# A change to a kernel

A Trainium2 kernel in raw Bass. Each change is traced through the code before it is run; then its result is given, and at the end why.

## The inputs

From the reference program:

~~~python
kernel_name = 'mk_vit_tower_d2_tok_img768_r4_0a89f5'
~~~

The reference program's inputs, by name, type and shape:

~~~text
x: float32 [8, 64, 112, 112]
L0_tok_W: float32 [192, 576]
L0_tok_b: float32 [192]
L0_attn_W_qkv: float32 [192, 576]
L0_attn_W_proj: float32 [192, 192]
L0_attn_b_proj: float32 [192]
L0_attn_temp: float32 [8, 1, 1]
L0_ffn_fc1_w: float32 [768, 192]
L0_ffn_fc1_b: float32 [768]
L0_ffn_fc2_w: float32 [192, 768]
L0_ffn_fc2_b: float32 [192]
L0_ffn_gate_pair: float32 [6, 2, 192]
L0_ffn_atom_in_w: float32 [5, 768, 192]
L0_ffn_atom_in_b: float32 [5, 768]
L0_ffn_atom_out_w: float32 [5, 192, 768]
L0_ffn_atom_out_b: float32 [5, 192]
L0_ffn_balance_bias: float32 [6, 2]
L1_attn_Wq: float32 [192, 192]
L1_attn_Wk: float32 [192, 192]
L1_attn_Wv: float32 [192, 192]
L1_attn_Wu: float32 [192, 192]
L1_attn_Wg: float32 [36, 192]
L1_attn_Wo: float32 [192, 192]
L1_attn_prior_mu: float32 [1, 1, 12, 16]
L1_attn_prior_log_tau: float32 [1, 1, 12, 1]
L1_ffn_ln_w: float32 [192]
L1_ffn_w_router: float32 [192, 16]
L1_ffn_wi: float32 [16, 192, 768]
L1_ffn_wo: float32 [16, 768, 192]
~~~

## The kernel

This version passes the check below. Parts that the changes do not touch are left out, as marked.

~~~python
from contextlib import ExitStack
import numpy as np
import concourse.bass as bass
from concourse import mybir
ALU = mybir.AluOpType
ACT = mybir.ActivationFunctionType
AX = mybir.AxisListType
F32 = mybir.dt.float32
U32 = mybir.dt.uint32
B, CIN, IMG = 8, 64, 112
D = 192
DH = D // 2
OUTW = IMG // 2
T = 2 * OUTW
L = OUTW * OUTW
NC = L // T
NQ = NC // 4
# ... lines 18 to 20 left out
F = 768
FT = F // 128
HL, HD = 12, 16
HP = 32
NCLS, NAT = 6, 5
CP = 32
E, CAP = 16, 64
EP = 32
RN, SD, MEAN, PROB = D, D + 1, D + 2, D + 3
# ... lines 30 to 37 left out
XR_AT = 6528
# ... lines 39 to 69 left out
class Steps:
    def __init__(self, sem, names):
        self.sem, self.names, self.at = sem, names.split(), 0
    def mark(self, instruction, name):
        assert self.names[self.at % len(self.names)] == name, (name, self.names, self.at)
        instruction.then_inc(self.sem, 1)
        self.at += 1
    def value(self, done, name):
        return done * len(self.names) + self.names.index(name) + 1
def build_tower(nc, xin, packed, out, rows, wi, wo_e, nb=B):
    where, total = pack_columns()
    ctx = ExitStack()
    with ctx:
        def sb(name, shape, dt=F32):
            return ctx.enter_context(nc.sbuf_tensor(name, shape, dt))
        def sem(name):
            return ctx.enter_context(nc.semaphore(name))
        W = sb("W", [128, where["atom_out"][1]])
        PS = ctx.enter_context(nc.psum_tensor("PS", [128, 8, 512], F32))
        def w(name):
            p, at, n = where[name]
            return W[0:p, at:at + n]
        def bank(k, p, n):
            return PS[0:p, k, 0:n]
        def spread(ap, axis, n):
            ap = ap.unsqueeze(axis)
            shape = list(ap.shape)
            shape[axis] = n
            return ap.broadcast_to(shape)
# ... lines 99 to 102 left out
        ident, tri, ones, zeros = w("ident"), w("tri"), w("ones"), w("zeros")
# ... lines 104 to 106 left out
        U = sb("U", [128, STAGE_COLUMNS])
        atom_out = U[:, PIECE_AT:PIECE_AT + PIECE * D].rearrange("p (k n) -> p k n", k=PIECE)
        top = {}
        def stage(name, shape):
            n = int(np.prod(shape[1:]))
            group = next(g for g, names in GROUPS.items() if name in names.split())
            at = top.setdefault(group, STARTS.get(group, 0))
            top[group] = at + n
            assert top[group] <= STAGE_COLUMNS, name
            flat = U[0:shape[0], at:at + n]
            letters = "abcd"[:len(shape) - 1]
            return flat.rearrange(f"p ({' '.join(letters)}) -> p {' '.join(letters)}",
                                  **dict(zip(letters, shape[1:])))
# ... lines 120 to 124 left out
        xg = sb("xg", [T, 4, D])
# ... lines 126 to 141 left out
        t1sb = stage("t1sb", [DH, 2, D])
        mix = stage("mix", [DH, 2, D])
        hid = stage("hid", [128, FT, 4, T])
# ... lines 145 to 150 stand in the diff
        cext = sb("cext", [NCLS, 2])
        cflag = sb("cflag", [NCLS, 2])
        cdiag = sb("cdiag", [NCLS, 2, NCLS])
        cflagb = sb("cflagb", [128, 2 * NCLS])
# ... lines 155 to 161 stand in the diff
        GU = D + 2 * HL
        ug = stage("ug", [T, 4, GU])
        usum = stage("usum", [T, 4, D])
        uprod = stage("uprod", [T, 4, D])
# ... lines 166 to 194 left out
        xR = U[0:DH, XR_AT:XR_AT + 2 * 4 * T].rearrange("p (k c t) -> p k c t", k=2, c=4)
        osq = U[0:T, o3_at + 3 * HL * 3 * HD:o3_at + 3 * HL * 3 * HD + 2 * D].rearrange("p (c n) -> p c n", c=2)
        lg = stage("lg", [T, E, NC])
        onehot = stage("onehot", [T, E, NC])
        prio = stage("prio", [T, E, NC])
# ... lines 200 to 204 left out
        posx = sb("posx", [T, NC])
# ... lines 206 to 227 left out
        S = {n: sem(n) for n in (
            "held packed_in atoms_in piece_in x_in0 x_in1 leads_given slots_kept "
            "conv_done conv_out xg_ready gram_read xh_ready turned xt_ready mix_done bias_in att_rsum h1_ready "
            "fc1_done gelu_done patches_done h2_ready ug_done ug_out gates_kept before_kept us_done uprod_done s_kept "
            "qk_done v_done rope_done qk_ready v_out squared rn_ready c_ready v3_ready kt_done qt_done kt_out qt_out "
            "s_done s_out st_done st_out o_done o_out osum_ready osq_out ovar osd_out oln_ready "
# ... lines 234 to 236 left out
        dA = Steps(sem("vector_conv"), "stat agg keep rstd nbias")
        aA = Steps(sem("scalar_conv"), "sd")
        dB = Steps(sem("vector_mix"), "g0 g1 g2 gk pk pq rnorm rqt l0 l1 l2 rowm rsum att t1 mix")
        pB = Steps(sem("tensor_mix"), "mirror gw qk t1 mix")
        aB = Steps(sem("scalar_mix"), "norm exp")
# ... lines 242 to 249 stand in the diff
        dR3 = Steps(sem("vector_rstd3"), "class stat agg rstd0 rstd nbias")
        aR3 = Steps(sem("scalar_sd3"), "sd0 sd")
        dG = Steps(sem("vector_sums"), "max maxT diag shift scan0 scan1 excl sum eps einv al be0 be ga0 ga1 ga")
        pG = Steps(sem("tensor_sums"), "maxT max sums")
        aG = Steps(sem("scalar_sums"), "exp gates state0")
        dH = Steps(sem("vector_squares"), "ss0 ss1")
        dN = Steps(sem("vector_norms"), "nmax0 nrec0 nmax1 nrec1")
        dL = Steps(sem("vector_head_norm"), "rec0 rec1")
        dT = Steps(sem("vector_stats4"), "stat agg keep")
        lF = Steps(sem("pool_running"), "zero")
        lK = Steps(sem("pool_weights"), "k00 k10 k20 k01 k11 k21 q0 q1 q2")
        lA = Steps(sem("pool_sums"), "a0 a1")
        dI = Steps(sem("vector_rms"), "mean sq ms rn keep")
        dQ = Steps(sem("vector_rstd4"), "one_sd rstd")
        aQ = Steps(sem("scalar_sd4"), "sd")
        aI = Steps(sem("scalar_rms"), "rms")
        dR = Steps(sem("vector_route"), "scale max shift eq first lowest onehot psum prob prs keepp scan excl prio "
                                        "under keep pz pos posx")
        aR = Steps(sem("scalar_route"), "exp")
        pR = Steps(sem("tensor_route"), "sums")
        dS = Steps(sem("vector_setup"), "vsum vmean vmid pad state sel xcT slots gsq gss nmax nrec gate router tau taumu s0 s1 s2 invt")
        aS = Steps(sem("scalar_setup"), "gnorm tau")
        dM = Steps(sem("vector_indices"), "zero empty gather minus1")
# ... lines 273 to 283 left out
        def hold(eng):
            eng.sem_inc(S["held"], 1)
# ... lines 286 to 291 left out
        def _(sp):
# ... lines 293 to 319 left out
            def kept(b):
                sp.wait_ge(dR.sem, dR.value(b, "keepp"))
                hold(sp)
                sp.wait_ge(S["x_kept"], NQ * b + NQ + 1)
                hold(sp)
            def kept_and_stored(b, first, end):
                with sp.Fori(first, end) as i:
                    keep_rows(b, i)
                    store(b, i)
# ... lines 329 to 334 left out
            sp.wait_ge(pE.sem, pE.value(0, "out0"))
            load_piece(1)
            with sp.Fori(0, nb - 1) as b:
                with sp.Fori(0, NQ) as i:
# ... lines 339 to 348 stand in the diff
                sp.dma_start(w1[s], wi[bass.ds(e, 1)].rearrange("a p (k n) -> p (a k) n", k=2))\
                    .then_inc(S[f"w1_in{s}"], 16)
                sp.dma_start(w2[s], wo_e[bass.ds(e, 1)].rearrange("a p (k n) -> p (a k) n", k=FT))\
                    .then_inc(S[f"w2_in{s}"], 16)
            sp.wait_ge(S["h2_ready"], 2 * NQ * nb + 2)
# ... lines 354 to 361 left out
        def _(pe):
            mm, tr = nc.tensor.matmul, nc.tensor.transpose
# ... lines 364 to 382 left out
            def fill(b, i):
                g = b * NQ + i
                pe.wait_ge(S["slots_kept"], g + 1)
                for c in range(4):
                    pe.wait_ge(S["pick_ready"], 4 * g + c + 1)
                    mm(PS[:, 6, 2 * D:2 * D + E], pick[:, c, :],
                       one(onehot[:, :, bass.ds(4 * i + c, 1)].rearrange("p e c -> p c e")),
                       start=c == 0, stop=c == 3, skip_group_check=True).then_inc(S["slots_done"], 1)
# ... lines 391 to 425 left out
            def chain_mirror(b):
                pe.wait_ge(dB.sem, dB.value(b, "g1"))
                pB.mark(tr(bank(2, DH, DH), gram[:, 0, DH:D], ident[0:DH, 0:DH]), "mirror")
            def chain_products(b):
                pe.wait_ge(dB.sem, dB.value(b, "g2"))
# ... lines 431 to 436 left out
            def chain_logits(b):
                pe.wait_ge(dB.sem, dB.value(b, "pq"))
# ... lines 439 to 449 left out
            def chain_projected(b):
                pe.wait_ge(dB.sem, dB.value(b, "att"))
# ... lines 452 to 455 left out
            def chain_mixing(b):
                pe.wait_ge(dB.sem, dB.value(b, "t1"))
# ... lines 458 to 462 left out
            def router_turn(b, n, p, bk, x):
                pe.wait_ge(S["rt_xh"], 2 * (b * NQ + n) + p + 1)
                for j in range(2):
                    for k in range(2):
                        t = tr(PS[0:DH, bk, (2 * k + j) * T:(2 * k + j + 1) * T],
                               x[:, 2 * p + j, k * DH:(k + 1) * DH], ident[0:T, 0:T])
                t.then_inc(S["rt_turned"], 1)
            def router_logits(b, n, bk, x):
                pe.wait_ge(S["rt_xt"], 2 * (b * NQ + n) + 2)
                for c in range(4):
                    for k in range(2):
                        m = mm(PS[0:T, bk, 4 * T + c * E:4 * T + (c + 1) * E], x[:, k, c, :], halves["router"][:, k, 0:E],
                               start=k == 0, stop=k == 1)
# ... lines 476 to 484 stand in the diff
                    chain_products(b)
# ... lines 486 to 493 stand in the diff
                    for p in range(2):
                        pe.wait_ge(S["xt_ready"], 2 * q + p + 3)
                        pe.wait_ge(S["h1_ready"], 2 * g + p + 1)
# ... lines 497 to 520 stand in the diff
                               ident[0:NCLS, 0:NCLS])
                    pE.mark(m, "turned")
# ... lines 523 to 532 left out
                def class_back():
                    pe.wait_ge(aE.sem, aE.value(b, "hidT"))
                    for t in range(8):
                        p = 128 if t < 6 else 96
                        m = tr(PS[:, 4 + t // 4, (t % 4) * 128:(t % 4) * 128 + p],
                               chT[0:p, t // 4, (t % 4) * 128:(t % 4 + 1) * 128], ident[0:p, 0:p])
# ... lines 539 to 551 stand in the diff
                    for t in range(first, end):
                        j = t % 4
# ... lines 554 to 564 stand in the diff
                            m = mm(PS[:, 2 + f % 4, 0:4 * T], halves["fc1"][:, k, f * 128:(f + 1) * 128],
                                   xT[:, k, :, :].rearrange("p c t -> p (c t)"), start=k == 0, stop=k == 1)
                        m.then_inc(S["fc1_done"], 1)
                def turn_next(i):
                    for p in range(2):
                        turn(b * (TPASS * NQ) + NQ + i + 1, p)
                def fc2_of(i):
                    g = b * NQ + i
                    pe.wait_ge(S["gelu_done"], FT * g + FT)
                    for p in range(2):
                        pe.wait_ge(S["h2_ready"], 2 * g + p + 1)
                        if p == 0:
                            pe.wait_ge(S["h1_ready"], 2 * NQ * b + 2 * NQ + 2)
                        for j in range(2):
                            for k in range(FT):
# ... lines 580 to 623 stand in the diff
                    for p in range(2):
                        pe.wait_ge(S["xt_ready"], 2 * q + p + 3)
# ... lines 626 to 638 left out
            def back(b, more):
# ... lines 640 to 852 left out
            with pe.Fori(0, nb - 1) as b:
                back(b, more=True)
                front(b + 1, after=b)
# ... lines 856 to 865 stand in the diff
                pe.wait_ge(S["moe_x"], e + 1)
                for n in range(4):
# ... lines 868 to 903 left out
        def _(act):
# ... lines 905 to 919 left out
            def residual(b, i):
                for p in range(2):
                    act.wait_ge(S["res_ready"], 2 * (b * NQ + i) + p + 1)
                    for c in (2 * p, 2 * p + 1):
                        row = one(ch(h, i, c))
                        m = A(hs[:, c, :], row[:, 0:D], ACT.Identity, scale=row[:, SD:SD + 1],
                              bias=row[:, MEAN:MEAN + 1])
# ... lines 927 to 935 left out
            def router_rows(b, n, x):
                act.wait_ge(S["rt_xh"], 2 * (b * NQ + n) + 2)
                hold(act)
                A(ch(hx, n, 0, 4), x[:, :, :], ACT.Copy).then_inc(S["x_kept"], 1)
            def router_turned(b, n, p, bk, to):
                act.wait_ge(S["rt_turned"], 2 * (b * NQ + n) + p + 1)
                A(to[:, :, 2 * p:2 * p + 2, :], bank(bk, DH, 4 * T).rearrange("p (k c t) -> p k c t", k=2, c=2),
                  ACT.Copy).then_inc(S["rt_xt"], 1)
            def router_kept(b, n, bk):
                act.wait_ge(S["lg_done"], b * NQ + n + 1)
                hold(act)
                A(lg[:, :, bass.ds(4 * n, 4)].rearrange("p e c -> p c e"),
                  PS[0:T, bk, 4 * T:4 * T + 4 * E].rearrange("p (c e) -> p c e", c=4), ACT.Copy)\
# ... lines 949 to 958 stand in the diff
                act.wait_ge(pB.sem, pB.value(b, "qk"))
                aB.mark(A(norm0[:, :], bank(3, DH, D + 2), ACT.Sqrt), "norm")
            def chain_exp(b):
                act.wait_ge(dB.sem, dB.value(b, "rowm"))
# ... lines 963 to 965 left out
            def route_exp(b):
                act.wait_ge(dR.sem, dR.value(b, "shift"))
                aR.mark(A(rtmp[:, :, :], rtmp[:, :, :], ACT.Exp), "exp")
            def front(b, after=None):
# ... lines 970 to 972 left out
                def first_normal(i, p):
# ... lines 974 to 976 left out
                    for c in (2 * p, 2 * p + 1):
                        m = A(xh[:, c, :], one(ch(hc, i, c)), ACT.Identity, scale=ch(rs[0], i, c),
                              bias=ch(nbias0, i, c))
                    m.then_inc(S["xh_ready"], 1)
                act.wait_ge(dA.sem, dA.value(b * NQ + NQ - 1, "nbias"))
                if after is not None:
                    act.wait_ge(S["rt_turned"], 2 * NQ * b - 2)
                    act.wait_ge(S["x_kept"], NQ * b)
# ... lines 985 to 990 left out
                        first_normal(i + 1, p)
                for i in range(NQ - 1):
# ... lines 993 to 1010 stand in the diff
                    g = b * NQ + i
                    act.wait_ge(S["patches_done"], 2 * g + 2)
                    for f in range(FT):
                        act.wait_ge(S["fc1_done"], FT * g + f + 1)
                        A(hid[:, f, :, :].rearrange("p c t -> p (c t)"), PS[:, 2 + f % 4, 0:4 * T], ACT.Gelu,
                          bias=w("fc1_b")[:, f:f + 1]).then_inc(S["gelu_done"], 1)
                def turned_next(i):
                    xt_out(b * (TPASS * NQ) + NQ + i + 1)
                    left(i)
                def left(i):
# ... lines 1021 to 1029 stand in the diff
                aE.mark(A(chT[96:128, 1, 0:256], PS[96:128, 5, 0:256], ACT.Copy), "hidT")
                act.wait_ge(dE.sem, dE.value(b, "sum"))
# ... lines 1032 to 1043 stand in the diff
                left(NQ - 1)
                act.wait_ge(dR3.sem, dR3.value(b, "agg"))
# ... lines 1046 to 1069 left out
            def back(b, more):
# ... lines 1071 to 1078 left out
                def normal(i, behind=None):
                    q = b * (TPASS * NQ) + 3 * NQ + i
                    if behind is not None:
                        act.wait_ge(S["rt_turned"], 2 * (b * NQ + behind) + 2)
                        act.wait_ge(S["x_kept"], b * NQ + behind + 2)
                        hold(act)
                    for p in range(2):
                        act.wait_ge(S["turned"], 2 * q + p + 1)
                        hold(act)
                        for c in (2 * p, 2 * p + 1):
                            m = A(xh[:, c, :], one(ch(hx, i, c)), ACT.Identity, scale=ch(rs[2], i, c),
                                  bias=ch(nbias, i, c))
# ... lines 1091 to 1210 left out
            with act.Fori(0, nb - 1) as b:
                back(b, more=True)
                front(b + 1, after=b)
# ... lines 1214 to 1220 stand in the diff
            def rows_turned(e):
                act.wait_ge(S["moe_turned"], e + 1)
# ... lines 1223 to 1237 left out
        def _(dve):
            tt, ts, stt = nc.vector.tensor_tensor, nc.vector.tensor_scalar, nc.vector.scalar_tensor_tensor
            red, cp = nc.vector.tensor_reduce, nc.vector.tensor_copy
            def settle(steps, done, name):
                dve.wait_ge(steps.sem, steps.value(done, name))
# ... lines 1243 to 1308 left out
            def picks(b, i):
                for c in range(4):
                    dve.wait_ge(S["slots_done"], 4 * (b * NQ + i) + c + 1)
                    ts(pick[:, c, :], w("iota128"), ch(posx, i, c),
                       w("tokid")[:, bass.ds(b * NC + 4 * i + c, 1)], ALU.is_equal, ALU.mult)\
                        .then_inc(S["pick_ready"], 1)
# ... lines 1315 to 1324 left out
            def slots_sum(b):
                pair = slots[:, bass.ds(b // 2, 1), :].rearrange("p a e -> p (a e)")
                tt(pair, pair, PS[:, 6, 2 * D:2 * D + E], ALU.add).then_inc(S["slots_kept"], 1)
# ... lines 1328 to 1342 left out
            def conv_stage():
                with dve.Fori(0, NQ) as i:
                    for p in range(2):
                        dve.wait_ge(S["conv_done"], 2 * i + p + 3)
                        tt(ch(hc, i, 2 * p, 2), bank(4 + p, T, 2 * D).rearrange("p (c n) -> p c n", c=2),
                           spread(w("tok_b"), 1, 2), ALU.add).then_inc(S["conv_out"], 1)
# ... lines 1349 to 1387 left out
            def chain_mixing(b):
                dve.wait_ge(pB.sem, pB.value(b, "mix"))
                dB.mark(cp(mix[:, :, :], bank(3, DH, 2 * D).rearrange("p (k n) -> p k n", k=2)), "mix")
            def router_scale(b, n):
                dve.wait_ge(aQ.sem, aQ.value(b * NQ + n, "sd"))
                hold(dve)
                dQ.mark(ts(ch(h, n, 0, 4)[:, :, SD], ch(rs[3], n, 0, 4), 1.0, None, ALU.add), "one_sd")
                dQ.mark(nc.vector.reciprocal(ch(rs[3], n, 0, 4), ch(rs[3], n, 0, 4)), "rstd")
            def router_pair(b, n, p, x):
                if p == 0:
                    settle(dQ, b * NQ + n, "rstd")
                hold(dve)
                for c in (2 * p, 2 * p + 1):
                    m = ts(x[:, c, :], one(ch(hx, n, c)), one(ch(mv[3], n, c)[:, :, 0:1]), ch(rs[3], n, c),
# ... lines 1402 to 1411 stand in the diff
                dI.mark(tt(rn[:, :], rn[:, :], mv[3][:, :, 1], ALU.mult), "ms")
            def last_rms(b):
# ... lines 1414 to 1417 left out
            def route_choice(b):
                dve.wait_ge(S["lg_out"], NQ * b + NQ + 1)
                by_chunk = lg[:, :, :].rearrange("p e c -> p c e")
                dR.mark(tt(lg[:, :, :], lg[:, :, :], spread(rn[:, :], 1, E), ALU.mult), "scale")
                settle(dR, b, "scale")
                dR.mark(red(rmax[:, :], by_chunk, AX.X, ALU.max), "max")
                settle(dR, b, "max")
                dR.mark(tt(rtmp[:, :, :], lg[:, :, :], spread(rmax[:, :], 1, E), ALU.subtract), "shift")
                dR.mark(tt(prio[:, :, :], lg[:, :, :], spread(rmax[:, :], 1, E), ALU.is_equal), "eq")
                settle(dR, b, "eq")
                dR.mark(stt(prio[:, :, :], prio[:, :, :], -1000.0, spread(w("iota128")[:, 0:E], 2, NC), ALU.mult, ALU.add),
                        "first")
                settle(dR, b, "first")
                dR.mark(red(posx[:, :], prio[:, :, :].rearrange("p e c -> p c e"), AX.X, ALU.min), "lowest")
                settle(dR, b, "lowest")
                dR.mark(tt(onehot[:, :, :], prio[:, :, :], spread(posx[:, :], 1, E), ALU.is_equal), "onehot")
            def route_prob(b):
                dve.wait_ge(aR.sem, aR.value(b, "exp"))
                dR.mark(red(prob[:, :], rtmp[:, :, :].rearrange("p e c -> p c e"), AX.X, ALU.add), "psum")
                settle(dR, b, "psum")
                dR.mark(nc.vector.reciprocal(prob[:, :], prob[:, :]), "prob")
                settle(dR, b, "prob")
                dR.mark(tt(prs[:, :], prob[:, :], rn[:, :], ALU.mult), "prs")
                dR.mark(cp(h[:, :, PROB], prob[:, :]), "keepp")
# ... lines 1442 to 1453 stand in the diff
                dR.mark(ts(flat[1], flat[0], CAP + 0.5, None, ALU.is_lt), "under")
                settle(dR, b, "under")
                dR.mark(tt(flat[2], flat[2], flat[1], ALU.mult), "keep")
                settle(dR, b, "keep")
                dR.mark(tt(flat[1], flat[0], flat[2], ALU.mult), "pz")
                settle(dR, b, "pz")
                dR.mark(red(posx[:, :], rtmp[:, :, :].rearrange("p e c -> p c e"), AX.X, ALU.add), "pos")
                settle(dR, b, "pos")
                dR.mark(ts(posx[:, :], posx[:, :], w("poff")[:, bass.ds(b, 1)], None, ALU.add), "posx")
                settle(dR, b, "posx")
            def front(b, after=None):
# ... lines 1465 to 1472 left out
                def mixed(i, prepare_next):
                    g = b * NQ + i
                    for p in range(2):
                        dve.wait_ge(S["bias_in"], 2 * NQ * b + i + 1)
                        dve.wait_ge(S["mix_done"], 2 * g + p + 3)
                        add_pair(i, p, 6 + p, x=hc, to=hc).then_inc(S["h1_ready"], 1)
                    prepare_next()
                    dve.wait_ge(S["h1_ready"], 2 * g + 4)
                    stats(dC, g, i, 1, x=hc)
                h_class = hc[0:NCLS, 0, :]
                def next_quad(i):
                    normalise(b * (TPASS * NQ) + NQ + i + 1, i + 1, 1, x=hc)
                def first_normal():
                    dve.wait_ge(S["h1_ready"], 2 * NQ * b + 2 * NQ + 2)
# ... lines 1487 to 1490 left out
                    dE.mark(ts(xc[:, :], h_class, mv[1][0:NCLS, 0, 0:1], rs[1][0:NCLS, 0:1], ALU.subtract, ALU.mult),
                            "xc")
# ... lines 1493 to 1516 stand in the diff
                            dve.wait_ge(S["rows_written"], 16 * (after * NQ + i) + 32)
                        for p in range(2):
# ... lines 1519 to 1542 stand in the diff
                    dE.mark(nc.vector.reciprocal(csum[:, 2:3], csum[:, 2:3]), "nrec")
                    settle(dE, b, "nrec")
                    dE.mark(stt(clog[:, :], csum[:, 0:2], csum[:, 2:3], w("bal"), ALU.mult, ALU.add), "log")
# ... lines 1546 to 1553 left out
                    dE.mark(ts(cext[:, 0:1], cext[:, 1:2], 1.0, None, ALU.add), "p1")
                    settle(dE, b, "p1")
# ... lines 1556 to 1573 stand in the diff
                        for t in range(2):
                            n = 2 * a + t
# ... lines 1576 to 1583 left out
                    def outs(half):
                        dve.wait_ge(pE.sem, pE.value(b, "out" if half else "out0"))
                        for j in range(4):
                            name = f"out{4 * half + j}"
# ... lines 1588 to 1602 stand in the diff
                    dR3.mark(nc.vector.bn_stats(bns[:, 0, :], h[:, 0, 0:D]), "stat")
                    settle(dR3, b, "stat")
                    hold(dve)
                    dR3.mark(nc.vector.bn_aggr(mv[2][:, 0, :], bns[:, 0, :]), "agg")
                    settle(dR3, b, "agg")
                    def second_normal():
                        dve.wait_ge(aR3.sem, aR3.value(b, "sd0"))
# ... lines 1610 to 1616 stand in the diff
                    dR3.mark(stt(nbias[:, :], mv[2][:, :, 0], -1.0, rs[2][:, :], ALU.mult, ALU.mult), "nbias")
                    if after is not None:
# ... lines 1619 to 1638 left out
            def back(b, more):
# ... lines 1640 to 1647 left out
                if more:
                    for p in range(2):
                        dve.wait_ge(S["conv_done"], 2 * NQ * (b + 1) + p + 3)
                        tt(hc[:, 2 * p:2 * p + 2, :], bank(p, T, 2 * D).rearrange("p (c n) -> p c n", c=2),
                           spread(w("tok_b"), 1, 2), ALU.add).then_inc(S["conv_out"], 1)
                dve.wait_ge(pG.sem, pG.value(b, "sums"))
                cumf = cum[:, :, :].rearrange("p (k h) c -> p k (h c)", k=2)
                for k in range(2):
                    dG.mark(nc.vector.tensor_tensor_scan(cumf[:, k, :], w("reset")[:, 0:HL * NC], bank(6 + k, T, HL * NC),
                                                         0.0, ALU.mult, ALU.add), f"scan{k}")
# ... lines 1658 to 1703 left out
                def masked(i, c):
# ... lines 1705 to 1707 left out
                    for j in range(4):
                        dve.wait_ge(S["s_done"], 16 * g + 4 * c + j + 1)
                        tt(att[:, c % 2, :, j, :], bank(2 + j, T, 3 * T).rearrange("p (k t) -> p k t", k=3),
                           spread(tri, 1, 3), ALU.mult).then_inc(S["s_out"], 1)
# ... lines 1712 to 1751 left out
                def stage_h(i, first=False, last=False, behind=False):
# ... lines 1753 to 1791 left out
                    if last:
                        dve.wait_ge(S["rt_turned"], 2 * (b * NQ + NQ - 3) + 2)
                        dve.wait_ge(S["x_kept"], b * NQ + NQ - 1)
# ... lines 1795 to 1822 left out
            front(0)
            with dve.Fori(0, nb - 1) as b:
# ... lines 1825 to 1832 stand in the diff
            route_order(nb - 1)
            route_places(nb - 1)
            dve.wait_ge(S["x_kept"], NQ * nb + 1)
            with dve.Fori(0, NQ) as i:
                picks(nb - 1, i)
                unrouted(nb - 1, i)
                dve.wait_ge(S["slots_done"], 4 * (NQ * (nb - 1) + i) + 8)
                slots_sum(nb - 1)
            dve.wait_ge(S["slots_kept"], NQ * nb + 1)
# ... lines 1842 to 1884 left out
        def _(pool):
# ... lines 1886 to 1888 left out
            def add_bias(b, i, ready, name, x):
                pool.wait_ge(S["xh_ready"], ready)
                tt(ch(x, i, 0, 4), ch(x, i, 0, 4), spread(w(name), 1, 4), ALU.add).then_inc(S["bias_in"], 1)
# ... lines 1892 to 1896 left out
            def image(b, after=None):
                with pool.Fori(0, NQ) as i:
                    add_bias(b, i, 2 * (b * (TPASS * NQ) + i) + 2, "bproj", hc)
                if after is not None:
                    pool.wait_ge(S["x_kept"], NQ * after + NQ + 1)
# ... lines 1902 to 1929 left out
                def value_weights(i, p):
                    g = b * NQ + i
                    pair = slice(2 * p, 2 * p + 2)
                    pool.wait_ge(dN.sem, dN.value(g, f"nrec{p}"))
# ... lines 1934 to 1939 left out
                def weighted(i, p):
# ... lines 1941 to 1943 left out
                    for c in (2 * p, 2 * p + 1):
                        tt(v3[:, c, :, :, :], spread(vs[:, c, :].rearrange("p (h d) -> p h d", h=HL), 2, 3),
                           spread(ck[:, c, :, :], 3, HD), ALU.mult).then_inc(S["v3_ready"], 1)
# ... lines 1947 to 1967 left out
                def normal(i, p):
# ... lines 1969 to 1972 left out
                    tt(s, s, spread(mid, 3, HD), ALU.mult).then_inc(S["oln_ready"], 1)
# ... lines 1974 to 1997 left out
            pool.wait_ge(S["x_kept"], NQ * nb + 1)
            hold(pool)
            pool.wait_ge(S["lg_out"], NQ * nb + 1)
# ... lines 2001 to 2004 left out
            pool.wait_ge(S["rows_written"], 16 * NQ * nb + 16)
            pool.wait_ge(S["out_written"], 16 * NQ * nb + 16)
# ... lines 2007 to 2053 left out
def _packed(a):
# ... lines 2055 to 2071 left out
    reset = np.ones((E, NC), np.float32)
# ... lines 2073 to 2130 left out
~~~

## The check

Each version is built for the chip and then run in the instruction-level simulator with its race detector on. The run must end, and the outputs must be finite and agree with the reference within bounds. A version can fail by a data race, a semaphore race, a deadlock, NaN or inf, wrong values, a read of memory that it has not written, or a refusal by the build. The simulator fills memory that was never written with NaN and refuses most reads of bytes that still belong to an earlier tile.

## Change 1, to the kernel above

~~~diff
--- before.py
+++ after.py
@@ -145,6 +145,7 @@
         gate = w("gate").rearrange("p (r n) -> p r n", r=2)
         gss = sb("gss", [NCLS, 2])
         xcT = sb("xcT", [DH, 2, CP])
+        chT = stage("chT", [128, 2, 512])
         cprod = stage("cprod", [NCLS, 3, D])
         csum = sb("csum", [NCLS, 3])
         clog = sb("clog", [NCLS, 2])
@@ -155,7 +156,6 @@
         cpre = stage("cpre", [128, NAT * FT, NCLS])
         chid = stage("chid", [128, NAT, FT, NCLS])
         xc = stage("xc", [NCLS, D])
-        chT = stage("chT", [128, 2, 512])
         csel = sb("csel", [128, NAT, FT, NCLS])
         cbias = stage("cbias", [NCLS, D])
         cres = stage("cres", [NCLS, D])
@@ -242,8 +242,8 @@
         dC = Steps(sem("vector_stats2"), "stat agg keep")
         dR2 = Steps(sem("vector_rstd2"), "rstd0 rstd")
         aR2 = Steps(sem("scalar_sd2"), "sd0 sd")
-        dE = Steps(sem("vector_class"), "h xc prod sq sum nmax nrec log max min diff flag0 flag1 p1 p "
-                                        "diag0 diag1 pre flags sel bias0 bias out0 out1 out2 out3 out4 out5 out6 out7 res")
+        dE = Steps(sem("vector_class"), "h xc prod sq sum pre nmax nrec log max min diff flag0 flag1 p1 p "
+                                        "diag0 diag1 flags sel bias0 bias out0 out1 out2 out3 out4 out5 out6 out7 res")
         aE = Steps(sem("scalar_class"), "xcT hidT norm exp gelu")
         pE = Steps(sem("tensor_class"), "turned hidden back flags out0 out")
         dD = Steps(sem("vector_stats3"), "stat agg keep")
@@ -339,10 +339,10 @@
                     load(b + 1, i)
                 kept(b)
                 load_piece(0)
-                kept_and_stored(b, 0, 2)
+                kept_and_stored(b, 0, 3)
                 sp.wait_ge(pE.sem, pE.value(b + 1, "out0"))
                 load_piece(1)
-                kept_and_stored(b, 2, NQ)
+                kept_and_stored(b, 3, NQ)
             def expert_weights(e, s, first=False):
                 if not first:
                     sp.wait_ge(S["moe_o"], 2 * e + 1)
@@ -476,9 +476,14 @@
                 m.then_inc(S["lg_done"], 1)
             def last_turned(b):
                 for p in range(2):
-                    router_turn(b, NQ - 1, p, 4 + p, xg)
+                    router_turn(b, NQ - 1, p, 6 + p, xg)
             def last_logits(b):
                 router_logits(b, NQ - 1, 4, xR)
+            def route_sums(b):
+                pe.wait_ge(dR.sem, dR.value(b, "onehot"))
+                flat = onehot[:, :, :].rearrange("p e c -> p (e c)")
+                mm(bank(4, T, E * NC), tri, flat, start=True, stop=True)
+                pR.mark(mm(bank(5, T, E * NC), ones[0:T, 0:T], flat, start=True, stop=True), "sums")
             def front(b, after=None):
                 if after is None:
                     chain_mirror(b)
@@ -486,8 +491,6 @@
                     chain_logits(b)
                     chain_projected(b)
                     chain_mixing(b)
-                pe.wait_ge(dB.sem, dB.value(b, "mix"))
-                hold(pe)
                 def stage_c(i, more):
                     q = b * (TPASS * NQ) + i
                     g = b * NQ + i
@@ -497,24 +500,15 @@
                         tile_pair(p, 6 + p, xT, mix, D).then_inc(S["mix_done"], 1)
                         if more:
                             turn(q + 1, p)
-                def route_sums():
-                    pe.wait_ge(dR.sem, dR.value(after, "onehot"))
-                    flat = onehot[:, :, :].rearrange("p e c -> p (e c)")
-                    mm(bank(2, T, E * NC), tri, flat, start=True, stop=True)
-                    pR.mark(mm(bank(3, T, E * NC), ones[0:T, 0:T], flat, start=True, stop=True), "sums")
                 for p in range(2):
                     turn(b * (TPASS * NQ), p)
+                pe.wait_ge(dB.sem, dB.value(b, "mix"))
+                hold(pe)
                 for i in range(NQ):
                     stage_c(i, i < NQ - 1)
-                    if after is not None and i == 1:
-                        last_turned(after)
-                    if after is not None and i == 2:
-                        last_logits(after)
-                    if after is not None and i == 4:
-                        route_sums()
                 def class_turned():
                     pe.wait_ge(dE.sem, dE.value(b, "xc"))
-                    pe.wait_ge(S["gelu_done"], FT * NQ * b + 4)
+                    pe.wait_ge(S["gelu_done"], FT * (NQ * b + 1) + 4)
                     hold(pe)
                     for k in range(2):
                         m = tr(PS[0:DH, 5, k * NCLS:(k + 1) * NCLS], xc[:, k * DH:(k + 1) * DH],
@@ -539,13 +533,13 @@
                     pE.mark(m, "back")
                 def class_flags():
                     pe.wait_ge(dE.sem, dE.value(b, "diag1"))
-                    pe.wait_ge(S["gelu_done"], FT * (NQ * b + 1) + 3)
+                    pe.wait_ge(S["gelu_done"], FT * (NQ * b + 2) + 3)
                     pE.mark(mm(bank(4, 128, 2 * NCLS), ones[0:NCLS, :], cdiag[:, :, :].rearrange("p a n -> p (a n)"),
                                start=True, stop=True), "flags")
                 def class_out(half):
                     if half == 0:
                         pe.wait_ge(dE.sem, dE.value(b, "sel"))
-                    pe.wait_ge(S["gelu_done"], FT * (NQ * b + 2 + 2 * half) + 4)
+                    pe.wait_ge(S["gelu_done"], FT * (NQ * b + 3 + 2 * half) + 4)
                     pe.wait_ge(S["piece_in"], 16 * (2 * b + half) + 16)
                     hold(pe)
                     first, end = half * PIECE, (half + 1) * PIECE
@@ -554,11 +548,13 @@
                         m = mm(PS[CP * j:CP * j + NCLS, 5, 0:D], csel[:, t // FT, t % FT, :], atom_out[:, t - first, :],
                                start=t < first + 4, stop=t >= end - 4)
                     pE.mark(m, "out" if half else "out0")
-                def fc1_of(i):
+                def fc1_of(i, freed=lambda: None):
                     q = b * (TPASS * NQ) + NQ + i
                     g = b * NQ + i
                     pe.wait_ge(S["xt_ready"], 2 * q + 4)
                     for f in range(FT):
+                        if f == 2:
+                            freed()
                         if f >= 4:
                             pe.wait_ge(S["gelu_done"], FT * g + f - 3)
                         for k in range(2):
@@ -580,44 +576,71 @@
                                 m = mm(PS[0:T, 6 + p, j * D:(j + 1) * D], hid[:, k, 2 * p + j, :], fc2[:, k, :],
                                        start=k == 0, stop=k == FT - 1)
                         m.then_inc(S["patches_done"], 1)
-                def fed_quad(i):
+                def ordered():
+                    if after is not None:
+                        pe.wait_ge(dR.sem, dR.value(after, "prio"))
+                        hold(pe)
+                def hidden_read():
+                    pe.wait_ge(dE.sem, dE.value(b, "pre"))
+                    hold(pe)
+                def flags_read():
+                    pe.wait_ge(dE.sem, dE.value(b, "flags"))
+                    hold(pe)
+                def first_half_read():
+                    pe.wait_ge(dE.sem, dE.value(b, "out3"))
+                    hold(pe)
+                def second_half_read():
+                    pe.wait_ge(dE.sem, dE.value(b, "res"))
+                    hold(pe)
+                    if after is not None:
+                        pe.wait_ge(S["h2_ready"], 2 * (b * NQ + NQ - 1) + 1)
+                        fill(after, NQ - 2)
+                def filled(i):
                     if after is not None:
                         fill(after, i)
-                    fc2_of(i)
                 turn_next(-1)
                 if after is not None:
-                    pe.wait_ge(dR.sem, dR.value(after, "prio"))
+                    pe.wait_ge(S["h1_ready"], 2 * NQ * b + 2 * NQ + 2)
                     hold(pe)
+                    last_turned(after)
                 fc1_of(0)
+                if after is not None:
+                    pe.wait_ge(S["gelu_done"], FT * NQ * b + 3)
+                    hold(pe)
+                    last_logits(after)
+                turn_next(0)
+                fc2_of(0)
+                if after is not None:
+                    route_sums(after)
+                fc1_of(1, ordered)
+                turn_next(1)
                 class_turned()
-                turn_next(0)
                 class_hidden()
-                fed_quad(0)
+                filled(0)
+                fc2_of(1)
                 class_back()
-                pe.wait_ge(dE.sem, dE.value(b, "pre"))
-                fc1_of(1)
-                turn_next(1)
+                fc1_of(2, hidden_read)
+                turn_next(2)
                 class_flags()
-                fed_quad(1)
-                pe.wait_ge(dE.sem, dE.value(b, "flags"))
-                fc1_of(2)
-                turn_next(2)
+                filled(1)
+                fc2_of(2)
+                fc1_of(3, flags_read)
+                turn_next(3)
                 class_out(0)
-                fed_quad(2)
-                pe.wait_ge(dE.sem, dE.value(b, "out3"))
-                fc1_of(3)
-                turn_next(3)
-                fed_quad(3)
-                fc1_of(4)
+                filled(2)
+                fc2_of(3)
+                fc1_of(4, first_half_read)
                 turn_next(4)
-                class_out(1)
-                fed_quad(4)
-                pe.wait_ge(dE.sem, dE.value(b, "res"))
+                filled(3)
+                fc2_of(4)
                 fc1_of(5)
                 turn_next(5)
-                fed_quad(5)
-                fc1_of(NQ - 1)
-                fed_quad(NQ - 1)
+                class_out(1)
+                filled(4)
+                fc2_of(5)
+                fc1_of(NQ - 1, second_half_read)
+                filled(NQ - 1)
+                fc2_of(NQ - 1)
                 def stage_f(i, more):
                     q = b * (TPASS * NQ) + 2 * NQ + i
                     g = b * NQ + i
@@ -856,10 +879,7 @@
             back(nb - 1, more=False)
             last_turned(nb - 1)
             last_logits(nb - 1)
-            pe.wait_ge(dR.sem, dR.value(nb - 1, "onehot"))
-            flat = onehot[:, :, :].rearrange("p e c -> p (e c)")
-            mm(bank(2, T, E * NC), tri, flat, start=True, stop=True)
-            pR.mark(mm(bank(3, T, E * NC), ones[0:T, 0:T], flat, start=True, stop=True), "sums")
+            route_sums(nb - 1)
             with pe.Fori(0, NQ) as i:
                 fill(nb - 1, i)
             def turn_rows(e):
@@ -949,10 +969,9 @@
                     .then_inc(S["lg_out"], 1)
             def last_turned(b):
                 for p in range(2):
-                    router_turned(b, NQ - 1, p, 4 + p, xR)
+                    router_turned(b, NQ - 1, p, 6 + p, xR)
                 router_rows(b, NQ - 1, xg)
-            def last_kept(b):
-                router_kept(b, NQ - 1, 4)
+            def last_root(b):
                 act.wait_ge(dI.sem, dI.value(b, "ms"))
                 aI.mark(A(rn[:, :], rn[:, :], ACT.Sqrt, bias=eps_rms[0:T]), "rms")
             def chain_norm(b):
@@ -993,18 +1012,16 @@
                     mixed(i)
                     if after is not None and i == 0:
                         router_deviation(after, NQ - 1)
-                    if after is not None and i == 1:
-                        last_turned(after)
-                    if after is not None and i == 2:
-                        last_kept(after)
                     if after is not None and i == 3:
-                        route_exp(after)
+                        last_root(after)
                 xt_out(b * (TPASS * NQ) + NQ - 1)
                 def deviations(n, steps, chunks, name):
                     steps.mark(A(rs[n][:, chunks], mv[n][:, chunks, 1], ACT.Sqrt, bias=eps_ln[0:T]), name)
                 act.wait_ge(dC.sem, dC.value(b * NQ, "keep"))
                 deviations(1, aR2, slice(0, 4), "sd0")
                 xt_out(b * (TPASS * NQ) + NQ)
+                if after is not None:
+                    last_turned(after)
                 act.wait_ge(dC.sem, dC.value(b * NQ + NQ - 1, "keep"))
                 deviations(1, aR2, slice(4, NC), "sd")
                 def gelus(i):
@@ -1021,9 +1038,18 @@
                     if after is not None:
                         residual(after, i)
                 gelus(0)
+                if after is not None:
+                    router_kept(after, NQ - 1, 4)
+                turned_next(0)
+                if after is not None:
+                    route_exp(after)
+                gelus(1)
                 act.wait_ge(pE.sem, pE.value(b, "turned"))
                 aE.mark(A(xcT[:, :, 0:NCLS], bank(5, DH, 2 * NCLS).rearrange("p (k n) -> p k n", k=2), ACT.Copy), "xcT")
-                turned_next(0)
+                turned_next(1)
+                if after is not None:
+                    act.wait_ge(dR.sem, dR.value(after, "posx"))
+                    hold(act)
                 act.wait_ge(pE.sem, pE.value(b, "hidden"))
                 A(chT[:, 0, :], bank(4, 128, 512), ACT.Copy)
                 A(chT[0:96, 1, :], bank(5, 96, 512), ACT.Copy)
@@ -1032,12 +1058,12 @@
                 aE.mark(A(csum[:, 2:3], csum[:, 2:3], ACT.Sqrt), "norm")
                 act.wait_ge(dE.sem, dE.value(b, "diff"))
                 aE.mark(A(cext[:, 1:2], cext[:, 1:2], ACT.Exp), "exp")
-                gelus(1)
-                turned_next(1)
+                gelus(2)
+                turned_next(2)
                 act.wait_ge(dE.sem, dE.value(b, "pre"))
                 aE.mark(A(chid[:, :, :, :].rearrange("p a k n -> p (a k n)"),
                           cpre[:, :, :].rearrange("p a n -> p (a n)"), ACT.Gelu), "gelu")
-                with act.Fori(2, NQ - 1) as i:
+                with act.Fori(3, NQ - 1) as i:
                     gelus(i)
                     turned_next(i)
                 gelus(NQ - 1)
@@ -1214,7 +1240,8 @@
             back(nb - 1, more=False)
             router_deviation(nb - 1, NQ - 1)
             last_turned(nb - 1)
-            last_kept(nb - 1)
+            router_kept(nb - 1, NQ - 1, 4)
+            last_root(nb - 1)
             route_exp(nb - 1)
             with act.Fori(0, NQ) as i:
                 residual(nb - 1, i)
@@ -1402,10 +1429,11 @@
                            ALU.subtract, ALU.mult)
                 m.then_inc(S["rt_xh"], 1)
             def last_routed(b):
-                router_scale(b, NQ - 1)
                 for p in range(2):
                     router_pair(b, NQ - 1, p, xg)
             def last_square(b):
+                settle(dQ, b * NQ + NQ - 1, "rstd")
+                hold(dve)
                 dI.mark(cp(h[:, :, MEAN], mv[3][:, :, 0]), "mean")
                 dI.mark(tt(rn[:, :], rs[3][:, :], rs[3][:, :], ALU.mult), "sq")
                 settle(dI, b, "sq")
@@ -1442,12 +1470,12 @@
             def route_order(b):
                 dve.wait_ge(pR.sem, pR.value(b, "sums"))
                 flat = [t[:, :, :].rearrange("p e c -> p (e c)") for t in (prio, rtmp, onehot)]
-                dR.mark(nc.vector.tensor_tensor_scan(flat[0], w("reset")[:, 0:E * NC], bank(3, T, E * NC), 0.0,
+                dR.mark(nc.vector.tensor_tensor_scan(flat[0], w("reset")[:, 0:E * NC], bank(5, T, E * NC), 0.0,
                                                      ALU.mult, ALU.add), "scan")
                 settle(dR, b, "scan")
-                dR.mark(tt(flat[0], flat[0], bank(3, T, E * NC), ALU.subtract), "excl")
+                dR.mark(tt(flat[0], flat[0], bank(5, T, E * NC), ALU.subtract), "excl")
                 settle(dR, b, "excl")
-                dR.mark(tt(flat[0], flat[0], bank(2, T, E * NC), ALU.add), "prio")
+                dR.mark(tt(flat[0], flat[0], bank(4, T, E * NC), ALU.add), "prio")
             def route_places(b):
                 flat = [t[:, :, :].rearrange("p e c -> p (e c)") for t in (prio, rtmp, onehot)]
                 settle(dR, b, "prio")
@@ -1493,24 +1521,20 @@
                     next_quad(-1)
                 for i in range(NQ):
                     mixed(i, first_normal if i == NQ - 1 else lambda: None)
-                    if after is not None and i == 0:
-                        last_routed(after)
                     if after is not None and i == 1:
+                        router_scale(after, NQ - 1)
                         last_square(after)
                     if after is not None and i == 2:
+                        last_routed(after)
+                    if after is not None and i == 4:
                         last_rms(after)
-                        route_choice(after)
-                    if after is not None and i == 3:
-                        route_prob(after)
-                    if after is not None and i == 4:
-                        route_order(after)
                 dve.wait_ge(aR2.sem, aR2.value(b, "sd"))
                 dR2.mark(nc.vector.reciprocal(rs[1][:, 4:NC], rs[1][:, 4:NC]), "rstd")
                 settle(dR2, b, "rstd")
                 def patches(b, after):
                     def next_quad(i):
                         normalise(b * (TPASS * NQ) + NQ + i + 1, i + 1, 1, x=hc)
-                    def fed(i, amid=lambda: None, more_picks=True):
+                    def fed(i, amid=lambda: None):
                         g = b * NQ + i
                         if after is not None:
                             unrouted(after, i)
@@ -1519,24 +1543,40 @@
                             dve.wait_ge(S["bias_in"], 2 * NQ * b + NQ + i + 1)
                             dve.wait_ge(S["patches_done"], 2 * g + p + 3)
                             add_pair(i, p, 6 + p, x=hc).then_inc(S["h2_ready"], 1)
-                            if p == 0 and after is not None:
+                            if p == 0 and after is not None and 0 < i < NQ - 1:
                                 slots_sum(after)
-                                if more_picks:
-                                    picks(after, i + 1)
+                                picks(after, i)
                         dve.wait_ge(S["h2_ready"], 2 * g + 4)
                         amid()
                         stats(dD, g, i, 2)
-                    if after is not None:
-                        route_places(after)
-                        dve.wait_ge(S["x_kept"], NQ * after + NQ + 1)
-                        hold(dve)
-                        picks(after, 0)
                     settle(dE, b, "xc")
                     dE.mark(tt(cprod[:, 0:2, :], gate, spread(xc[:, :], 1, 2), ALU.mult), "prod")
                     dE.mark(tt(cprod[:, 2, :], xc[:, :], xc[:, :], ALU.mult), "sq")
                     settle(dE, b, "sq")
                     dE.mark(red(csum[:, :], cprod[:, :, :], AX.X, ALU.add), "sum")
                     next_quad(0)
+                    if after is not None:
+                        route_choice(after)
+                        route_prob(after)
+                        settle(dR, after, "keepp")
+                        hold(dve)
+                        dve.wait_ge(S["x_kept"], NQ * after + NQ + 1)
+                        hold(dve)
+                    fed(0)
+                    if after is not None:
+                        route_order(after)
+                    next_quad(1)
+                    if after is not None:
+                        route_places(after)
+                        picks(after, 0)
+                    fed(1)
+                    dve.wait_ge(pE.sem, pE.value(b, "back"))
+                    back = PS[:, 4:6, :].rearrange("p s c -> p (s c)").rearrange("p (t j n) -> p j t n", t=8, j=4)
+                    tt(cpre[:, 0:24, :].rearrange("p (j t) n -> p j t n", j=3), back[:, 0:3, :, 0:NCLS],
+                       spread(w("in_b")[:, 0:24].rearrange("p (j t) -> p j t", j=3), 3, NCLS), ALU.add)
+                    dE.mark(tt(cpre[:, 24:30, :], back[:, 3, 0:6, 0:NCLS],
+                               spread(w("in_b")[:, 24:30], 2, NCLS), ALU.add), "pre")
+                    next_quad(2)
                     dve.wait_ge(aE.sem, aE.value(b, "norm"))
                     dE.mark(ts(csum[:, 2:3], csum[:, 2:3], 1e-12, None, ALU.max), "nmax")
                     settle(dE, b, "nmax")
@@ -1556,18 +1596,10 @@
                     dE.mark(nc.vector.reciprocal(cext[:, 0:1], cext[:, 0:1]), "p")
                     for n in range(2):
                         dE.mark(ts(cdiag[:, n, :], ident[0:NCLS, 0:NCLS], cflag[:, n:n + 1], None, ALU.mult), f"diag{n}")
-                    fed(0)
-                    dve.wait_ge(pE.sem, pE.value(b, "back"))
-                    back = PS[:, 4:6, :].rearrange("p s c -> p (s c)").rearrange("p (t j n) -> p j t n", t=8, j=4)
-                    tt(cpre[:, 0:24, :].rearrange("p (j t) n -> p j t n", j=3), back[:, 0:3, :, 0:NCLS],
-                       spread(w("in_b")[:, 0:24].rearrange("p (j t) -> p j t", j=3), 3, NCLS), ALU.add)
-                    dE.mark(tt(cpre[:, 24:30, :], back[:, 3, 0:6, 0:NCLS],
-                               spread(w("in_b")[:, 24:30], 2, NCLS), ALU.add), "pre")
-                    next_quad(1)
                     dve.wait_ge(pE.sem, pE.value(b, "flags"))
                     dE.mark(cp(cflagb[:, :], bank(4, 128, 2 * NCLS)), "flags")
-                    fed(1)
-                    next_quad(2)
+                    fed(2)
+                    next_quad(3)
                     dve.wait_ge(aE.sem, aE.value(b, "gelu"))
                     settle(dE, b, "flags")
                     for a in range(3):
@@ -1588,15 +1620,17 @@
                             dE.mark(tt(cbias[:, :], cbias[:, :], PS[CP * j:CP * j + NCLS, 5, 0:D], ALU.add), name)
                             settle(dE, b, name)
                     outs(0)
-                    fed(2)
-                    next_quad(3)
                     fed(3)
                     next_quad(4)
+                    fed(4)
+                    next_quad(5)
                     outs(1)
                     dE.mark(stt(cres[:, :], cbias[:, :], cext[:, 0:1], cres[:, :], ALU.mult, ALU.add), "res")
-                    fed(4)
-                    next_quad(5)
                     fed(5)
+                    if after is not None:
+                        dve.wait_ge(S["slots_done"], 4 * (NQ * after + NQ - 2) + 8)
+                        slots_sum(after)
+                        picks(after, NQ - 1)
                     dve.wait_ge(dE.sem, dE.value(b, "res"))
                     dR3.mark(cp(h[0:NCLS, 0, 0:D], cres[:, :]), "class")
                     settle(dR3, b, "class")
@@ -1610,7 +1644,10 @@
                         dR3.mark(nc.vector.reciprocal(rs[2][:, 0:4], rs[2][:, 0:4]), "rstd0")
                         settle(dR3, b, "rstd0")
                         normalise(b * (TPASS * NQ) + 2 * NQ, 0, 2)
-                    fed(NQ - 1, second_normal, more_picks=False)
+                    fed(NQ - 1, second_normal)
+                    if after is not None:
+                        dve.wait_ge(S["slots_done"], 4 * (NQ * after + NQ - 1) + 8)
+                        slots_sum(after)
                     dve.wait_ge(aR3.sem, aR3.value(b, "sd"))
                     dR3.mark(nc.vector.reciprocal(rs[2][:, 4:NC], rs[2][:, 4:NC]), "rstd")
                     settle(dR3, b, "rstd")
@@ -1825,8 +1862,9 @@
                 back(b, more=True)
                 front(b + 1, after=b)
             back(nb - 1, more=False)
+            router_scale(nb - 1, NQ - 1)
+            last_square(nb - 1)
             last_routed(nb - 1)
-            last_square(nb - 1)
             last_rms(nb - 1)
             route_choice(nb - 1)
             route_prob(nb - 1)
~~~

### Trace

1. Hunks in order.
   - `chT` is staged before `cprod`, moving offsets inside its group of `U`.
   - `dE` puts "pre" after "sum".
   - SP splits its stores at 3 instead of 2.
   - PE: `last_turned` moves to banks 6 and 7. `route_sums` moves to banks 4 and 5 and becomes shared. The `dB` "mix" wait follows the first turns. Class gelu thresholds rise by one quad. `fc1_of` gets a `freed` hook at f == 2, and fills lag one quad.
   - The PE tail calls `route_sums`.
   - ACT: `last_kept` becomes `router_kept` plus `last_root`, and `router_kept` and `route_exp` move among the gelus. A "posx" wait precedes `chT`.
   - DVE: `router_scale` leaves `last_routed`, routing moves into `patches`, and `slots_sum` and `picks` are shifted. The tail is reordered.

2. Step names, since `mark` asserts order.
   - The `dE` trace on DVE is xc, prod, sq, sum, then `fed(0)`, `fed(1)`, pre, then nmax through diag1, flags, sel. This matches the new string.
   - `dR` runs choice, prob, order, places, as its string does.
   - `dQ` one_sd and rstd come from `router_scale` at i == 1. `last_square` settles rstd, then `last_routed` uses it.
   - `dI` "rn" and "keep" come in `last_rms` at i == 4, after ACT `last_root` at i == 3, which needs only "ms" from i == 1.
   - The assertion holds.

3. Do banks 6 and 7 clash in `last_turned(after)`?
   - Stage C wrote them, and the new wait `h1_ready >= 2*NQ*b + 2*NQ + 2` covers all 14 pairs over the base of 2.
   - ACT reads the turned blocks into `xR` and increments `rt_xt`. `router_logits` waits for both, and `fc2_of(0)` stands behind it on PE. Ordered.

4. Is bank 4 free for `last_logits`?
   - FT = 6, so f = 0..5 uses banks 2, 3, 4, 5, 2, 3.
   - Bank 4 is read by gelu f = 2, and `gelu_done >= FT*NQ*b + 3` is exactly that.
   - `router_kept` then reads bank 4 and raises `lg_out`. DVE's `route_choice` waits for it, and `route_sums` waits for "onehot". Bank 5 was read by gelu f = 3, and `fc2_of(0)` waited for FT*g + 6. Closed.

5. Who guards banks 4 and 5 against `fc1_of(1)`? Its f = 0, 1 use banks 2 and 3. At f == 2 `ordered` waits for "prio", which is after "scan" and "excl", the last readers of bank 5, and is itself the reader of bank 4.

6. Class banks.
   - `class_turned` writes bank 5 after `FT*(NQ*b+1)+4`, which is f = 3 of quad 1. Bank 4's f = 2 is then read too.
   - `fc1_of(2, hidden_read)` waits for "pre" before bank 4.
   - Flags wait for quad 2's f = 2, and `fc1_of(3, flags_read)` waits for "flags".
   - `class_out(0)` waits for quad 3's f = 3, and `fc1_of(4, first_half_read)` waits for "out3".
   - `class_out(1)` follows `fc1_of(5)`, and quad 6 waits for "res". All agree.

7. Does routing deadlock?
   - PE: logits, `turn_next(0)`, `fc2_of(0)`, then "onehot".
   - DVE: `next_quad(0)`, choice (needs `lg_out`), prob (needs ACT "exp").
   - ACT: `gelus(0)`, `router_kept`, `turned_next(0)`, `route_exp`. `turned_next(0)` includes `left(0)`, so `residual(after, 0)` waits for `res_ready >= 2*(b*NQ+i)+p+1`.
   - If `unrouted(after, 0)` were its producer from zero, DVE would sit in `route_prob` and ACT in `residual`, for ever.
   - The producer and any priming are left out. The form 2g+p+1 is that of the primed `h1_ready` free wait in `stage_c`, whose base is 2. DVE's overwrite of `h` in `fed(i)` after `residual` read it also suggests that `unrouted` follows `residual`. Under that reading the wait is met by the previous quad. It stays a risk, not a finding.

8. Remaining waits for a cycle.
   - ACT waits for "posx" after `turned_next(1)`. DVE reaches it through `fed(0)`, order, `next_quad(1)` and places. These need `fc2_of(0)` and `route_sums`, both already issued.
   - ACT then waits for "diff" before `gelus(2)`. DVE reaches it after `fed(1)` and "back". PE reaches `class_back` after `filled(0)` and `fc2_of(1)`, which need `picks(after, 0)` and gelus of quad 1, already done.
   - SP stores quads 0 to 2 before waiting for "out0". `class_out(0)` precedes `fc2_of(3)`, and DVE's `fed(0..2)` precede `outs(0)`, so SP advances. `fed(3)` needs rows 3, sent after out0. No cycle.

9. Fills in bank 6, columns 384 to 400.
   - `filled(0)` waits for `picks(after, 0)`, which follows `fed(0)`, so bank 6's pair 0 has been read.
   - `fed(1)` sums it after `patches_done` for quad 1, which PE raises after the fill. `picks(after, 1)` then feeds `filled(1)`, whose `slots_kept` wait covers the sum.
   - The middle quads repeat this; `fed(5)` handles fill 4 and `picks(5)`.
   - `second_half_read` waits `h2_ready >= 2*(b*NQ+6)+1`: base 2 plus 11, quad 5's pair 0. `fill(5)` follows. DVE waits `4*(NQ*after+5)+8`, base 4 plus 24, which is fill 5 complete; it sums and picks 6.
   - `fill(6)` goes before `fc2_of(6)`. Each group starts with its own first matmul while bank 6 has no open group, so the clear of the 2 KiB bank that the Trainium skill's PSUM page describes hurts nothing.

10. Does the last `slots_sum` collide?
    - It now comes after `fed(NQ - 1, second_normal)`, so no `h2_ready` covers it, and `second_normal` has already released the first quad of the next stage. The PSUM page says two engines on one bank and quadrant at once raise a collision.
    - Stage F's output bank and waits lie in lines left out. The shown lines put no writer of bank 6 there, so this remains an exposure without a proven fault.

11. Storage.
    - `unrouted(after, 0)` now precedes `route_places`. Its body is left out, but "keepp" and `x_kept` are settled before it. If it read `posx`, quad 0 would be wrong.
    - `chT` is written only after "posx", so reuse of routing scratch is ordered, while `onehot` stays live for the fills. GROUPS and STARTS are left out.
    - `xR` is read before `lg_done`, and `load_piece(0)` waits for "keepp" and `x_kept`, later than both.
    - The tail's `route_sums` writes banks 4 and 5, and `route_order` reads the same.

12. Weighing. Every printed wait meets its count and no printed cycle exists. The riskiest new access is `route_sums` writing banks 4 and 5 between fc1 groups, closed by the "onehot" wait before it and by "prio" in `ordered` after it. The unseen risks rank as the last `slots_sum` in bank 6, then overlays of `U`, then `res_ready`. The forecast is that the version passes, with a data race as the likeliest failure.

Verdict before the run: it passes the check (chance of passing: 62 in 100).

### Result

The version passed the check. It also gave the right result on a Trainium2 chip.

## Why change 1 passed

A near version failed with a data race:

~~~text
RaceCondition: Single-core race (core 0)
READ(rs3) without proper synchronization with prior op WRITE(rs3) which is DVE instruction #1061, but this READ is only synchronized with DVE instructions through #1058.
Prior Instruction I-11887 : DVE Reciprocal out=[dt.float32@rs3_set+24:[[28, 112], [1, 4]]] in=[dt.float32@rs3_set+24:[[28, 112], [1, 4]]]  update:S[vector_rstd4]++1
Current Instruction I-11889 : DVE TensorTensor out=[dt.float32@rn_set:[[28, 112], [1, 28]]] in=[dt.float32@rs3_set:[[28, 112], [1, 28]], dt.float32@rs3_set:[[28, 112], [1, 28]]] op=AluOpType.mult  update:S[vector_rms]++1
~~~

From that version to this one:

~~~diff
--- before.py
+++ after.py
@@ -1048,4 +1048,7 @@
                 aE.mark(A(xcT[:, :, 0:NCLS], bank(5, DH, 2 * NCLS).rearrange("p (k n) -> p k n", k=2), ACT.Copy), "xcT")
                 turned_next(1)
+                if after is not None:
+                    act.wait_ge(dR.sem, dR.value(after, "posx"))
+                    hold(act)
                 act.wait_ge(pE.sem, pE.value(b, "hidden"))
                 A(chT[:, 0, :], bank(4, 128, 512), ACT.Copy)
@@ -1430,4 +1433,6 @@
                     router_pair(b, NQ - 1, p, xg)
             def last_square(b):
+                settle(dQ, b * NQ + NQ - 1, "rstd")
+                hold(dve)
                 dI.mark(cp(h[:, :, MEAN], mv[3][:, :, 0]), "mean")
                 dI.mark(tt(rn[:, :], rs[3][:, :], rs[3][:, :], ALU.mult), "sq")
@@ -1554,4 +1559,6 @@
                         route_choice(after)
                         route_prob(after)
+                        settle(dR, after, "keepp")
+                        hold(dve)
                         dve.wait_ge(S["x_kept"], NQ * after + NQ + 1)
                         hold(dve)
~~~

The place where the near version broke is `last_square`. Before change 1, `last_routed` called `router_scale` and then `router_pair`, whose `settle(dQ, b * NQ + n, "rstd")` at p == 0 stood between the reciprocal into `rs[3]` and `last_square`. The change runs `router_scale` and `last_square` together at i == 1 and `last_routed` only at i == 2, so that wait now comes after the read. The added `settle(dQ, b * NQ + NQ - 1, "rstd")` restores it.

The near version lacks this line, and the message names the pair; it also lacks the "posx" and "keepp" waits of the diff, about which the message says nothing. I-11887 is the Reciprocal on `rs3_set+24`, four columns (chunks 24 to 27, quad 6 of NQ = 7), updating vector_rstd4. I-11889 is the mult that reads all 28 columns into `rn_set`, the "sq" step. The read is synchronised only through DVE #1058, and the write is #1061.

The deciding rule is in the message and agrees with the Trainium skill's VectorE page: program order on VectorE does not make a read after a write safe without a semaphore. That page also measured that one intervening DVE op removed the stale read, and the "mean" copy is issued between the two. No chip run of the near version is shown.

The trace in hindsight. Step 2 decided it, though only in passing: "`last_square` settles rstd, then `last_routed` uses it". It did not ask what the early read of `rs[3]` would lack without that line, and step 12 named `route_sums` as the riskiest access instead. Step 7 rested on a guess about priming `res_ready`; the run ended, so that wait is met. Step 10 left stage F's use of bank 6 open, and step 11 left the overlays of `U` and the body of `unrouted` open. The pass shows no race or wrong value from them in the simulator, and the chip run gave the right result; the deciding lines remain left out.

To carry over. When a change moves a VectorE read ahead of a helper that used to run first, check whether that helper held the semaphore wait for the value read, and whether the reader now waits for the producer itself.
